# A change to a kernel

A Trainium2 kernel in raw Bass. Each change is traced through the code before it is run; then its result is given, and at the end why.

## The inputs

The reference program's inputs, by name, type and shape:

~~~text
x: float32 [2, 256, 512]
ctx_4096: float32 [2, 512, 512]
L0_attn_norm_w: float32 [512]
L0_attn_in_proj_w: float32 [18560, 512]
L0_attn_conv_w: float32 [10240, 4]
L0_attn_conv_b: float32 [10240]
L0_attn_dt_bias: float32 [128]
L0_attn_A_log: float32 [128]
L0_attn_Dp: float32 [128]
L0_attn_gnorm_w: float32 [8192]
L0_attn_out_proj_w: float32 [512, 8192]
L0_xattn_x1_scale: float32 [1]
L0_xattn_x1_zp: float32 [1]
L0_xattn_x2_scale: float32 [1]
L0_xattn_x2_zp: float32 [1]
L0_ffn_up: float32 [16, 32, 128]
L0_ffn_down: float32 [16, 128, 32]
L0_ffn_perm: int32 [512]
~~~

## The kernel

This version passes the check below. Parts that the changes do not touch are left out, as marked.

~~~python
from contextlib import ExitStack
import concourse.bass as bass
from concourse import mybir
F32 = mybir.dt.float32
F32R = mybir.dt.float32r
BF16 = mybir.dt.bfloat16
I32 = mybir.dt.int32
ALU = mybir.AluOpType
ACT = mybir.ActivationFunctionType
P = 128
BATCH, SEQ, D = 2, 256, 512
TOK = BATCH * SEQ
TT = TOK // P
DK = D // P
GROUPS, HEADS, HD = 8, 128, 64
# ... lines 16 to 18 left out
CT = GC // P
STEPS = GROUPS * CT
TAPS = 4
PAR = TAPS + 1
# ... lines 23 to 30 left out
E_RING = 4
# ... lines 32 to 38 left out
FIRST_STEPS = 4
FIRST_LOADED, FIRST_CAST = 14, 13
def wait(eng, sem, value):
    if isinstance(value, int) and value <= 0:
        return
    eng.wait_ge(sem, value)
def is_first(n):
    return isinstance(n, int) and n == 0
def is_last(n):
    return isinstance(n, int) and n == GROUPS - 1
def extra_of(n, t):
    if is_last(n):
        return None
    return {B_STEP: ("B", t), C_STEP: ("C", t)}.get(t)
def before(n):
    return n - 1
def step_tiles(n, t):
    if t == CT:
        return [(n, ("g", CT - 1))]
    extra = extra_of(n, t)
    back = (0, ("C0", 0)) if is_first(n) and t == 0 else (n, ("g", t - 1)) if t else (n - 1, ("g", CT - 1))
    return [(n, ("h", t))] + ([(n, extra)] if extra else []) + [back]
# ... lines 61 to 64 left out
def prepared_at(n, t):
    return following(n, t)[-1:] if is_first(n) and t == FIRST_STEPS else following(n, t)
# ... lines 67 to 82 left out
def conv_order(n, tile):
    if tile[0] == "B0":
        return 0
    order = [x for x in body_tiles(n) if x[0] != "g"].index(tile)
    return order + (1 if is_first(n) else LEAD_CONV)
def conv_index(n, tile):
# ... lines 89 to 94 stand in the diff
                  gnorm, quant, up, down, perm, perm_by_part, out):
    acs_dram = nc.dram_tensor("acs_rows", [HEADS, 3, BATCH, P], F32, kind="Internal").ap()
    with ExitStack() as ctx:
        def sb(name, shape, dt=F32):
            return ctx.enter_context(nc.sbuf_tensor(name, shape, dt))
        def psum(name, shape):
# ... lines 101 to 112 left out
        hid = sb("hid", [P, 4, TOK])
# ... lines 114 to 119 left out
        e = sb("e", [P, E_RING, 2, 3, BATCH, P])
# ... lines 121 to 132 left out
        curs = sb("curs", [P, 2 * CT])
# ... lines 134 to 168 left out
        ps_y = psum("ps_y", [P, 512])
        ps_t = psum("ps_t", [P, 512])
# ... lines 171 to 175 left out
        s_rows = [sem(f"rows_loaded{i}") for i in range(E_RING)]
# ... lines 177 to 188 left out
        s_gate = sem("gate_done")
        s_t = sem("turn_ready")
        s_tf = sem("turn_free")
# ... lines 192 to 198 left out
        s_z1 = sem("y_free")
        s_z = sem("z_done")
# ... lines 201 to 206 left out
        s_r = sem("rms_done")
        s_ou = sem("wo_used")
        s_oin = sem("out_half_ready")
        s_of = sem("out_added")
        s_curc = sem("conv_params")
        s_curg = sem("group_params")
        s_curs = sem("ssd_params")
# ... lines 214 to 286 left out
        up_hi, up_lo = (w[:, DK, :].rearrange("p (k m) -> p k m", k=DK) for w in (w_hi, w_lo))
        colrow = craw[0:1, :, :]
        f_hi, f_lo = h_hi, h_lo
        p_hi, p_lo = z_hi, z_lo
        gel = [gate[:, i:i + 2, :] for i in (0, 2)] + [hid[:, i:i + 2, :] for i in (0, 2)] + \
# ... lines 292 to 297 stand in the diff
            return ps_o[:, 2 * (u % 2):2 * (u % 2) + 2, :]
        def turn_bank(t):
            return feature_bank((t + 2) % TT)
        def batch_bank(b, h):
            return feature_bank((2 * b + h + 2) % TT)
        def in_batch(a, b, h):
            return a[:, 2 * h:2 * h + 2, b * SEQ:(b + 1) * SEQ]
        def two(bank):
            return bank.rearrange("p (k n) -> p k n", k=2)
# ... lines 307 to 314 left out
        def early(n, tile):
            return tile[0] == "B0" or (is_first(place(n, tile)[0]) and ring_index(n, tile) < EARLY)
# ... lines 317 to 321 left out
        def conv_dst(tile):
            if tile[0] == "h":
                return hid[:, tile[1] % 4, :]
# ... lines 325 to 329 left out
        def _(sp):
            def load_in(n, tile):
                j = tile_index(n, tile)
                wait(sp, s_lo, j - RAW_RING + 1)
# ... lines 334 to 345 left out
            def load_out(m, q):
                wait(sp, s_olo, CT * m + q - RAWO_RING + 1)
                sp.dma_start(rawo[:, q % RAWO_RING, :], w_out[bass.ds(CT * m + q, 1), :, :]
                             .rearrange("a p c -> (a p) c")).then_inc(s_rawo[q % RAWO_RING], 16)
            def load_rows(m, q):
                u = CT * m + q
                wait(sp, s_y, u - E_RING + 1)
                row = acs_dram[bass.ds(2 * u, 2), :, :, :].rearrange("h k b i -> (h k b i)")
                sp.dma_start(e[:, q % E_RING, :, :, :, :].rearrange("p h k b i -> p (h k b i)"),
                             row.partition_broadcast(P)).then_inc(s_rows[q % E_RING], 16)
            def load_context(c):
                wait(sp, s_q2, c - 1)
# ... lines 358 to 364 left out
            def step(n, t):
                if t + 1 < CT:
                    load_rows(n, t + 1)
                if t + 1 == CT and not is_last(n):
                    load_rows(n + 1, 0)
                for tile in after_following(n, t):
                    load_in(*tile)
                load_out(*lagged(n, t, 1))
                if is_last(n):
                    load_context(t)
# ... lines 375 to 392 left out
            for t in range(FIRST_STEPS, CT):
                step(0, t)
            with sp.Fori(1, GROUPS - 1) as n:
                for t in range(CT):
                    step(n, t)
            sp.dma_start(perm_row_i, perm.partition_broadcast(P)).then_inc(s_perm, 16)
            sp.dma_start(perm_col_i[:, :], perm_by_part).then_inc(s_perm, 16)
            for t in range(CT):
                step(GROUPS - 1, t)
# ... lines 402 to 410 left out
        def _(pool):
# ... lines 412 to 434 left out
            def split(j, slot):
                pool.wait_ge(s_hi, j + 1)
                wait(pool, s_in, j - W_RING + 1)
                pool.tensor_tensor(w_lo[:, slot, :], raw[:, slot, :], w_hi[:, slot, :].bitcast(F32),
                                   ALU.subtract).then_inc(s_lo, 1)
            def split_in(n, tile):
                split(tile_index(n, tile), w_slot(n, tile))
            def split_out(m, q):
                u = CT * m + q
                pool.wait_ge(s_ohi, u + 1)
                wait(pool, s_ou, u - WO_RING + 1)
                pool.tensor_tensor(wo_lo[:, q % WO_RING, :], rawo[:, q % RAWO_RING, :],
                                   wo_hi[:, q % WO_RING, :].bitcast(F32), ALU.subtract).then_inc(s_olo, 1)
            def rows_arrived(m, q):
                pool.wait_ge(s_rows[q % E_RING], 16 * (CT // E_RING * m + q // E_RING + 1))
            def mask_rows(m, q):
                for k in (0, 2):
                    d = e[:, q % E_RING, :, k, :, :]
                    last = pool.affine_select(out=d, in_=d, compare_op=ALU.is_ge, fill=MASKED, base=0,
                                              pattern=[[0, 2], [0, BATCH], [1, P]], channel_multiplier=-1)
                last.then_inc(s_msk, 1)
            def decays_off(m, q):
                u = CT * m + q
                pool.wait_ge(s_exp, 2 * u + 1)
                if q == 0:
                    pool.wait_ge(s_gm, 2 * m + 2)
                o = e[:, q % E_RING, :, 1, :, :].rearrange("p h b i -> p h (b i)")
                pool.tensor_tensor(o, o, gm[:, 1, :, :].rearrange("p b i -> p (b i)").unsqueeze(1)
                                   .broadcast_to([P, 2, BATCH * P]), ALU.mult).then_inc(s_mb, 1)
            def add_square(m, q):
                pool.wait_ge(s_sq, CT * m + q + 1)
                if q > 1:
                    pool.wait_ge(s_sqs, (CT - 1) * m + q - 1)
                pool.tensor_tensor(sqsum[:, :], sqsum[:, :], sq[:, :], ALU.add).then_inc(s_sqs, 1)
            def context_round(c):
                pool.wait_ge(s_cs, c + 1)
                pool.tensor_scalar(craw[:, c % 2, :], craw[:, c % 2, :], 255.0, MAGIC, ALU.min, ALU.add).then_inc(s_cc, 1)
            def group_rms(m):
                pool.wait_ge(s_ms, m + 1)
# ... lines 474 to 493 stand in the diff
            def mask_first(q):
                rows_arrived(0, q)
                mask_rows(0, q)
            split_first(0, 7)
            split_out(0, 0)
            split_first(7, 9)
            mask_first(0)
            mask_first(1)
            decays_off(0, 0)
# ... lines 503 to 509 stand in the diff
            for t in range(FIRST_STEPS, CT):
                step(0, t)
            with pool.Fori(1, GROUPS - 1) as n:
                for t in range(CT):
                    step(n, t)
# ... lines 515 to 526 stand in the diff
            pool.tensor_tensor(up_lo, up_raw, up_hi.bitcast(F32), ALU.subtract).then_inc(s_upl, 1)
            for k, dst in enumerate((qa, rstd)):
                for t in range(TT):
                    pool.wait_ge(s_ev, TT * k + t + 1)
                    pool.tensor_tensor(dst[:, t:t + 1], rstd[:, t:t + 1], half[:, 0, t:t + 1], ALU.pow).then_inc(s_ep, 1)
        @block.scalar
        def _(act):
            def cast(j, slot, loaded):
                act.wait_ge(s_raw[slot], loaded)
                wait(act, s_in, j - W_RING + 1)
                act.activation(w_hi[:, slot, :], raw[:, slot, :], ACT.Copy).then_inc(s_hi, 1)
            def cast_in(n, tile):
                cast(tile_index(n, tile), w_slot(n, tile), raw_count(n, tile))
            def cast_out(m, q):
                act.wait_ge(s_rawo[q % RAWO_RING], (CT // RAWO_RING * 16) * m + 16 * (q // RAWO_RING + 1))
                wait(act, s_ou, CT * m + q - WO_RING + 1)
                act.activation(wo_hi[:, q % WO_RING, :], rawo[:, q % RAWO_RING, :], ACT.Copy).then_inc(s_ohi, 1)
            def tap0(n, tile):
                act.wait_ge(s_in, tile_index(n, tile) + 1)
                if tile == ("h", 0):
                    act.wait_ge(s_curc, n + 1)
                if tile[0] == "h":
                    wait(act, s_z1, CT * n + tile[1] - 3)
                else:
                    act.wait_ge(s_sc, 2 * n + 2)
                at = param_slot(tile) * PAR
                act.activation(conv_dst(tile), in_bank(n, tile), ACT.Identity, scale=curc[:, at + 3:at + 4],
                               bias=curc[:, at + 4:at + 5]).then_inc(s_tap0, 1)
            def tanh_of(c, order, dst):
                act.wait_ge(s_taps, c + 1)
                wait(act, s_conv, c - 1)
                act.activation(th[:, order % 2, :], dst, ACT.Tanh, scale=0.5).then_inc(s_cth, 1)
            def conv_tanh(n, tile):
                tanh_of(conv_index(n, tile), conv_order(n, tile), conv_dst(tile))
            def tap0_first(tile):
                act.wait_ge(s_in, tile_index(0, tile) + 1)
                par, at = conv_par_of(tile)
                act.activation(conv_dst(tile), in_bank(0, tile), ACT.Identity, scale=par[:, at + 3:at + 4],
                               bias=par[:, at + 4:at + 5]).then_inc(s_tap0, 1)
            def gate_tanh(m, q):
                act.wait_ge(s_in, tile_index(m, ("g", q)) + 1)
                wait(act, s_gate, CT * m + q)
                act.activation(gth[:, :], in_bank(m, ("g", q)), ACT.Tanh, scale=0.5).then_inc(s_gth, 1)
            def exps(m, q):
                u = CT * m + q
                act.wait_ge(s_msk, u + 1)
                if q == 0:
                    act.wait_ge(s_curg, 2 * m + 2)
                for late in (0, 1):
                    for hh in range(2):
                        for b in range(BATCH):
                            h = 2 * q + hh
# ... lines 579 to 590 stand in the diff
                    wait(act, s_sqs, (CT - 1) * m + q - 1)
                act.activation(sqsum[:, :] if q == 0 else sq[:, :], z[:, q % 2, :], ACT.Square).then_inc(s_sq, 1)
            def context_scale(c):
                act.wait_ge(s_ctx[c % 2], 16 * (c // 2 + 1))
                act.wait_ge(s_qd, 1)
# ... lines 596 to 602 left out
                act.activation(sp_e, sp_a, ACT.Exp, scale=-1.0).then_inc(s_dta, 1)
            def dt_log():
                act.wait_ge(s_dtv, 2)
                act.activation(sp_l, sp_w, ACT.Ln).then_inc(s_dta, 1)
            def dt_inverse():
# ... lines 608 to 632 stand in the diff
            act.wait_ge(s_wdt, 16)
            act.activation(wo_hi[:, dt_slot, :], wdt_raw, ACT.Copy).then_inc(s_pa, 1)
            act.wait_ge(s_par, 16 * 8)
            act.activation(hcol[:, 2:3], hcol[:, 1:2], ACT.Exp).then_inc(s_pa, 1)
            cast_first(0, 2)
# ... lines 638 to 644 left out
            tap0(0, ("h", 0))
            dt_inverse()
            tap0_first(("C0", 0))
            conv_tanh(0, ("B0", 0))
            cast_first(6, 7)
            conv_tanh(0, ("h", 0))
            gate_tanh(0, 0)
            cast_out(0, 0)
            cast_first(7, 8)
            conv_tanh(0, ("C0", 0))
            tap0(0, ("h", 1))
            cast_first(8, 10)
            tap0(0, ("h", 2))
            conv_tanh(0, ("h", 1))
            exps(0, 0)
            gate_tanh(0, 1)
            exps(0, 1)
# ... lines 662 to 673 stand in the diff
                for t in range(CT):
                    step(n, t)
# ... lines 676 to 690 stand in the diff
            act.activation(up_hi, up_raw, ACT.Copy).then_inc(s_uph, 1)
            def norm_scale(t):
                act.wait_ge(s_aff, t + 1)
                act.activation(e1[:, t, :], res[:, t, :], ACT.Relu, scale=qa[:, t:t + 1],
                               bias=qb[:, t:t + 1]).then_inc(s_x1, 1)
# ... lines 696 to 744 left out
        def _(dve):
# ... lines 746 to 781 left out
            def start_residual(k):
                dve.tensor_scalar(res[:, k, :], res[:, k, :], resc[:, 0, k:k + 1], resc[:, 1, k:k + 1],
                                  ALU.mult, ALU.subtract).then_inc(s_res, 1)
            def dt_abs():
                dve.wait_ge(s_dt, 1)
                step_of(dve.tensor_scalar(sp_v, ps_y[:, :], hcol[:, 0:1], None, ALU.add))
# ... lines 788 to 800 left out
            def dt_scan():
                for b in range(BATCH):
                    seq = slice(b * SEQ, (b + 1) * SEQ)
                    last = dve.tensor_tensor_scan(acs[:, seq], one_row[:, seq], r1[:, seq], 0.0, ALU.mult, ALU.add)
                last.then_inc(s_dtv, 1)
            def dt_keep():
                dve.wait_ge(s_dtt, 1)
                dve.tensor_scalar(naT[:, :, :], ps_t[:, :].rearrange("p (c h) -> p c h", c=TT), -1.0, None,
                                  ALU.mult).then_inc(s_dtT, 1)
                dve.wait_ge(s_dtt, 2)
                dve.tensor_scalar(dtT[:, :, :], ps_y[:, :].rearrange("p (c h) -> p c h", c=TT), 0.5, None,
                                  ALU.mult).then_inc(s_dtT, 1)
                dve.wait_ge(s_dtT, 2)
            def skip_params():
                dve.wait_ge(s_skip, 1)
                step_of(dve.tensor_scalar(skipgn[:, :, 0:CT], ps_t[:, 0:GROUPS * CT]
# ... lines 817 to 843 left out
            def taps_of(c, dst, bank, par, at):
                dve.wait_ge(s_tap0, c + 1)
                y = dst.rearrange("p (b s) -> p b s", b=BATCH)
                src = bank.rearrange("p (b s) -> p b s", b=BATCH)
                for a in range(1, TAPS):
                    last = dve.scalar_tensor_tensor(y[:, :, a:], src[:, :, 0:SEQ - a], par[:, at + 3 - a:at + 4 - a],
# ... lines 850 to 857 left out
            def taps(n, tile):
                taps_of(conv_index(n, tile), conv_dst(tile), in_bank(n, tile), *conv_par_of(tile))
            def conv_silu(n, tile):
                silu_of(conv_index(n, tile), conv_order(n, tile), conv_dst(tile))
            def gated(m, q):
                dve.wait_ge(s_gth, CT * m + q + 1)
                dve.scalar_tensor_tensor(gate[:, q % 4, :], gth[:, :], 1.0, in_bank(m, ("g", q)), ALU.add, ALU.mult)\
                   .then_inc(s_gate, 1)
            def turned(m, q):
                u = CT * m + q
                dve.wait_ge(s_t, u + 1)
                wait(dve, s_y, u - 1)
                dve.tensor_tensor(
                    hdt[:, q % 2, :, :].rearrange("p c (h d) -> p c h d", h=2),
                    ps_t[:, :].rearrange("p (c h d) -> p c h d", c=TT, h=2),
                    dtg[:, :, 2 * q:2 * q + 2].unsqueeze(3).broadcast_to([P, TT, 2, HD]),
                    ALU.mult).then_inc(s_tf, 1)
            def masked_first_half(n):
                wait(dve, s_mb, CT * n)
                wait(dve, s_ma, CT * n)
                dve.wait_ge(s_sc, 2 * n + 1)
                src = ps_t[:, :].rearrange("p (b i) -> p b i", b=BATCH)
                dve.tensor_scalar(gm[:, 0:2, :, :].rearrange("p k b i -> p b k i"),
                                  src.rearrange("p b (k i) -> p b k i", k=2), 0.25, None, ALU.mult).then_inc(s_gm, 1)
            def masked_second_half(n):
                dve.wait_ge(s_sc, 2 * n + 2)
                dve.tensor_scalar(gm[:, 2, :, :].rearrange("p b i -> p (b i)"), ps_y[:, 0:BATCH * P], 0.25, None,
                                  ALU.mult).then_inc(s_gm, 1)
            def decays_diagonal(m, q):
                u = CT * m + q
                dve.wait_ge(s_exp, 2 * u + 2)
                if q == 0:
                    dve.wait_ge(s_gm, 2 * m + 2)
                a = e[:, q % E_RING, :, 0::2, :, :].rearrange("p h k b i -> p h k (b i)")
                g = gm[:, 0::2, :, :].rearrange("p k b i -> p k (b i)").unsqueeze(1)\
                    .broadcast_to([P, 2, 2, BATCH * P])
                dve.tensor_tensor(a, a, g, ALU.mult).then_inc(s_ma, 1)
            def conv_params(n):
                dve.wait_ge(s_tap0, LEAD_CONV + NCONV * n)
                dve.wait_ge(s_taps, LEAD_CONV + NCONV * n)
                dve.tensor_copy(curc[:, :], convp[:, bass.ds(n, 1), :].rearrange("p a c -> p (a c)"))\
                   .then_inc(s_curc, 1)
                dve.wait_ge(s_curc, n + 1)
            def group_params(n):
                wait(dve, s_exp, 2 * CT * n)
                wait(dve, s_tf, CT * n)
                dve.tensor_copy(dtg[:, :, :], dtT[:, :, bass.ds(n * GH, GH)]).then_inc(s_curg, 1)
                dve.tensor_copy(nag[:, :, :], naT[:, :, bass.ds(n * GH, GH)]).then_inc(s_curg, 1)
                dve.wait_ge(s_curg, 2 * n + 2)
            def ssd_params(m):
                wait(dve, s_zhi, CT * m)
                wait(dve, s_zlo, CT * m)
# ... lines 910 to 921 stand in the diff
                u = CT * m + q
                dve.wait_ge(s_zhi, u + 1)
                wait(dve, s_ou, u - 3)
                dve.scalar_tensor_tensor(z_lo[:, q % 4, :], z[:, q % 2, :], curs[:, CT + q:CT + q + 1],
                                         z_hi[:, q % 4, :].bitcast(F32), ALU.mult, ALU.subtract).then_inc(s_zlo, 1)
            def mean_square(m):
                dve.wait_ge(s_ss, m + 1)
                dve.tensor_scalar(ssum[:, :], ps_t[:, 0:TT], 1.0 / (4 * GC), EPS, ALU.mult, ALU.add)\
                   .then_inc(s_ms, 1)
# ... lines 931 to 967 stand in the diff
            dt_w()
            taps(0, ("B0", 0))
            taps(0, ("h", 0))
            dt_sum()
            dt_scan()
            conv_silu(0, ("B0", 0))
            taps(0, ("C0", 0))
            dt_keep()
            conv_silu(0, ("h", 0))
            gated(0, 0)
            conv_silu(0, ("C0", 0))
            taps(0, ("h", 1))
            group_params(0)
            masked_first_half(0)
            taps(0, ("h", 2))
            conv_silu(0, ("h", 1))
            masked_second_half(0)
            turned(0, 0)
# ... lines 986 to 999 stand in the diff
            dve.wait_ge(s_res, TT)
            with dve.Fori(1, GROUPS - 1) as n:
                for t in range(CT):
                    step(n, t)
            quant_params()
# ... lines 1005 to 1018 stand in the diff
            z_low(last_m, CT - 1)
            mean_square(last_m)
            one_hot(3)
            def variance(t, eps, scale):
                dve.wait_ge(s_v, chain[0])
# ... lines 1024 to 1029 left out
            def first_statistics(t):
                dve.wait_ge(s_of, TT * last_m + t + 1)
# ... lines 1032 to 1075 left out
            dve.wait_ge(s_r, GROUPS)
            dve.wait_ge(s_oin, 1)
            add_output(0)
            add_output(1)
# ... lines 1080 to 1083 left out
            dve.wait_ge(s_ou, STEPS)
            add_output(2)
# ... lines 1086 to 1090 left out
            add_output(3)
# ... lines 1092 to 1133 left out
        def _(pe):
# ... lines 1135 to 1140 left out
            for _ in range(WARM):
                pe.matmul(ps_y[:, 0:P], ident[:, :], ident[:, :], start=True, stop=True)
# ... lines 1143 to 1148 left out
            for k in range(DK):
                pe.wait_ge(s_nlo, k + 1)
                cols = slice(k * P, (k + 1) * P)
                last = split3(ps_y[:, :], (wo_hi[:, dt_slot, cols], wo_lo[:, dt_slot, cols]),
# ... lines 1153 to 1156 left out
            pe.matmul(ps_t[:, 0:GROUPS * CT], sel[:, :], d2[:, :], start=True, stop=True).then_inc(s_skip, 1)
            def project_tile(j, slot, bank):
                pe.wait_ge(s_lo, j + 1)
                for k in range(DK):
                    cols = slice(k * P, (k + 1) * P)
                    last = split3(bank, (w_hi[:, slot, cols], w_lo[:, slot, cols]), (h_hi[:, k, :], h_lo[:, k, :]),
                                  k == 0, k == DK - 1)
                last.then_inc(s_in, 1)
            def bank_taken_from(n, tile):
# ... lines 1166 to 1168 left out
                back = i - (EARLY if is_first(b) and i < EARLY + 2 else 2)
                if is_first(b) and back < LEAD:
# ... lines 1171 to 1174 left out
                if kind == ("g", CT - 1):
                    pe.wait_ge(s_gate, CT * c)
                elif kind[0] == "g":
                    pe.wait_ge(s_gate, CT * c + kind[1] + 1)
                else:
                    pe.wait_ge(s_taps, conv_index(c, kind) + 1)
            def project(n, tile):
                bank_taken_from(n, tile)
                project_tile(tile_index(n, tile), w_slot(n, tile), in_bank(n, tile))
            def dt_turn():
                pe.wait_ge(s_dtv, 3)
                pe.wait_ge(s_v, 2 * TT + 8)
                for part, bank in ((acs, ps_t), (dt_h, ps_y)):
                    for t in range(TT):
                        last = pe.transpose(bank[:, t * P:(t + 1) * P], part[:, t * P:(t + 1) * P], ident[:, :])
                    last.then_inc(s_dtt, 1)
# ... lines 1191 to 1199 stand in the diff
                    last = pe.transpose(ps_t[:, c * P:(c + 1) * P], hid[:, q % 4, c * P:(c + 1) * P], ident[:, :])
                last.then_inc(s_t, 1)
            def scores(n):
                pe.wait_ge(s_conv, LEAD_CONV + NCONV * n + (1 if is_first(n) else 0))
# ... lines 1204 to 1216 stand in the diff
                                     start=True, stop=True)
                last.then_inc(s_sc, 1)
            def outputs(m, q):
                u = CT * m + q
# ... lines 1221 to 1229 stand in the diff
                        for hh in range(2):
# ... lines 1231 to 1251 stand in the diff
                    for part in (sqsum, sq):
                        last = pe.matmul(ps_t[:, t:t + 1], part[:, t * P:(t + 1) * P], ones[:, :],
                                         start=(part is sqsum), stop=(part is sq))
                last.then_inc(s_ss, 1)
            def out_tile(m, q):
                u = CT * m + q
                pe.wait_ge(s_zlo, u + 1)
                pe.wait_ge(s_olo, u + 1)
                if is_first(m) and q == 0:
                    pe.wait_ge(s_taps, conv_index(0, ("h", 2)) + 1)
                    pe.wait_ge(s_gate, 1)
                for t in range(TT):
                    cols = slice(t * P, (t + 1) * P)
                    if q == 0:
                        wait(pe, s_of, TT * m - TT + t + 1)
                    last = split3(out_bank(t), (z_hi[:, q % 4, cols], z_lo[:, q % 4, cols]),
                                  (wo_hi[:, q % WO_RING, :], wo_lo[:, q % WO_RING, :]), q == 0, q == CT - 1)
                    if is_last(m) and q == CT - 1 and t == 1:
                        last.then_inc(s_oin, 1)
                last.then_inc(s_ou, 1)
# ... lines 1272 to 1286 stand in the diff
            project_first(0, 5)
            dt_turn()
            project_first(5, 7)
            scores(0)
            project_first(7, 8)
            turn(0, 0)
            turn(0, 1)
            outputs(0, 0)
# ... lines 1295 to 1301 stand in the diff
                for t in range(CT):
                    step(n, t)
# ... lines 1304 to 1316 stand in the diff
                    pe.matmul(bank, ones_b[:, :], q2[:, 0, :], start=True, stop=True, skip_group_check=True)
            def column_product(b):
                for t in (2 * b, 2 * b + 1):
                    pe.wait_ge(s_of, TT * last_m + t + 1)
                    pe.matmul(out_bank(t), negrow[:, :], colrow[:, b, :], start=True, stop=False,
# ... lines 1322 to 1343 left out
            def turn_features(t):
# ... lines 1345 to 1348 left out
                for k in range(DK):
                    at = (k % 2) * SEQ + (t % 2) * P
                    last = pe.transpose(batch_bank(b, k // 2)[:, at:at + P], e1[:, t, k * P:(k + 1) * P], ident[:, :])
                if t % 2:
                    last.then_inc(s_ft, 1)
            def take_half(b, h):
                pe.wait_ge(s_tp, 2 * DK)
                pe.wait_ge(s_flo, 2 * b + 2)
                seq = slice(b * SEQ, (b + 1) * SEQ)
                for i in range(2):
                    k = 2 * h + i
                    for d in range(DK):
                        for part in (f_hi, f_lo):
                            last = pe.matmul(batch_bank(b, h)[:, i * SEQ:(i + 1) * SEQ], take[:, d, k * P:(k + 1) * P],
# ... lines 1363 to 1365 left out
            def up_unit(b, kk, jj):
# ... lines 1367 to 1370 left out
                wait(pe, s_gl, u - 1)
                seq = slice(b * SEQ, (b + 1) * SEQ)
                for i in range(2):
                    for w, p in ((up_hi, p_hi), (up_hi, p_lo), (up_lo, p_hi)):
                        for j in (2 * jj, 2 * jj + 1):
                            r, k = slice(FD * j, FD * (j + 1)), 2 * kk + i
                            last = pe.matmul(ps_o[:, j, i * SEQ:(i + 1) * SEQ], w[r, k, :], p[r, k, seq],
                                             start=(w is up_hi and p is p_hi), stop=(w is up_lo), skip_group_check=True)
                last.then_inc(s_up, 1)
            def down_half(b, kk):
                pe.wait_ge(s_gl, unit_of(b, kk, 1) + 1)
                for i in range(2):
                    for j in range(4):
                        last = pe.matmul(batch_bank(b, kk)[FD * j:FD * (j + 1), i * SEQ:(i + 1) * SEQ],
                                         down_sb[:, 4 * (2 * kk + i) + j, :],
                                         gel[unit_of(b, kk, j // 2)][:, j % 2, i * SEQ:(i + 1) * SEQ],
# ... lines 1387 to 1398 left out
            pe.wait_ge(s_gate, STEPS)
# ... lines 1400 to 1405 left out
            keep_busy(ps_t[:, :], WARM_A)
            pe.wait_ge(s_z1, STEPS)
# ... lines 1408 to 1447 left out
def lay_out(np, i):
    w = np.asarray(i["L0_attn_in_proj_w"])
    bcn = GROUPS * P
    def tiles(rows):
        r = rows.reshape(-1, P, DK, P)
        return r.transpose(0, 3, 2, 1)
    gate_t = tiles(w[:INNER])
    hid_t = tiles(w[INNER:2 * INNER])
    b_t = tiles(w[2 * INNER:2 * INNER + bcn])
    c_t = tiles(w[2 * INNER + bcn:2 * INNER + 2 * bcn])
# ... lines 1458 to 1463 left out
    stream.append(gate_t[STEPS - 1])
    w_in = np.stack(stream).reshape(-1, P, DK * P)
    w_dt = tiles(w[2 * INNER + 2 * bcn:]).reshape(P, DK * P)
    w_out = np.asarray(i["L0_attn_out_proj_w"]).T.reshape(STEPS, P, D)
# ... lines 1468 to 1490 left out
def kernel(**inputs):
# ... lines 1492 to 1504 left out
    return r.results[0]["out_x"].reshape(BATCH, SEQ, D)
~~~

## The check

Each version is built for the chip and then run in the instruction-level simulator with its race detector on. The run must end, and the outputs must be finite and agree with the reference within bounds. A version can fail by a data race, a semaphore race, a deadlock, NaN or inf, wrong values, a read of memory that it has not written, or a refusal by the build. The simulator fills memory that was never written with NaN and refuses most reads of bytes that still belong to an earlier tile. The race detector takes semaphore waits and drains, with what follows from them, as order. Queue order serves between TensorE's matmuls and transposes, except in the row-tile case below; on another engine it does not order a compute instruction's write after an earlier compute instruction's read, whatever the distance. It also counts as data races, when nothing orders them, two engines on one PSUM bank and 32-partition quadrant, reads included; two matmuls from different row tiles of one tiling mode into one bank and quadrant; and two Pool instructions in which different Q7 cores both read or both write the same 16 partitions, the cores being counted from each operand's start partition. A wait on an engine's compute instruction covers its earlier compute instructions. Most reads of SBUF or PSUM bytes last written under another tensor's name are refused, padding included.

## Change 1, to the kernel above

~~~diff
--- before.py
+++ after.py
@@ -89,6 +89,9 @@
     return NCONV * n + conv_order(n, tile)
 def param_slot(tile):
     return {"B": 0, "C": 1, "B0": 0, "C0": 1}.get(tile[0], 2 + tile[1])
+def lagged_h(n, t):
+    m, q = lagged(n, t, 1)
+    return m, ("h", q)
 def lagged(n, t, lag):
     return (n, t - lag) if t >= lag else (n - 1, t - lag + CT)
 def decoder_layer(nc, x, ctx_in, w_in, w_dt, w_out, conv_first, conv_par, norm_w, dt_bias, a_log, d_skip,
@@ -292,6 +295,8 @@
             [e_flat[:, i:i + 2, :] for i in (4, 6, 8)] + [bc[:, :, :]]
         def out_bank(t):
             return ps_o[:, t, :]
+        def y_bank(q):
+            return ps_t[:, :] if q % 2 else ps_y[:, :]
         def feature_bank(k):
             return (ps_in[:, 0, :], ps_in[:, 1, :], ps_y[:, :], ps_t[:, :])[k]
         def up_banks(u):
@@ -474,20 +479,30 @@
                 pool.tensor_tensor(rgrp[:, :], ssum[:, :], half[:, 0, :], ALU.pow).then_inc(s_r, 1)
             def step(n, t):
                 tiles = prepared_at(n, t)
-                decays_off(*lagged(n, t, 2))
-                if t == 3:
+                m, q = lagged(n, t, 3)
+                rows_arrived(*lagged(n, t, 1))
+                if t % 2 == 0:
+                    decays_off(*lagged(n, t, 2))
+                    mask_rows(*lagged(n, t, 1))
+                    for tile in tiles[:-1]:
+                        split_in(*tile)
+                    decays_off(*lagged(n, t, 1))
+                    if q:
+                        add_square(m, q)
+                    split_in(*tiles[-1])
+                    split_out(*lagged(n, t, 2))
+                else:
+                    split_out(*lagged(n, t, 2))
+                    mask_rows(*lagged(n, t, 1))
+                    for tile in tiles[:-1]:
+                        split_in(*tile)
+                    if q:
+                        add_square(m, q)
+                    split_in(*tiles[-1])
+                if t == 3 and not is_first(n):
                     group_rms(n - 1)
-                for tile in tiles[:-1]:
-                    split_in(*tile)
-                rows_arrived(n, t)
-                split_in(*tiles[-1])
-                m, q = lagged(n, t, 3)
-                if q:
-                    add_square(m, q)
-                mask_rows(n, t)
                 if is_last(n) and t >= 1:
                     context_round(t - 1)
-                split_out(*lagged(n, t, 2))
             def split_first(lo, hi):
                 for tile in first_stream()[lo:hi]:
                     split_in(0, tile)
@@ -503,7 +518,6 @@
             split_first(9, 10)
             decays_off(0, 1)
             mask_first(2)
-            mask_first(3)
             split_first(10, 12)
             split_out(0, 1)
             split_first(12, FIRST_CAST)
@@ -515,12 +529,14 @@
             for t in range(CT):
                 step(GROUPS - 1, t)
             last_m = GROUPS - 1
+            rows_arrived(last_m, CT - 1)
             decays_off(last_m, CT - 2)
-            add_square(last_m, CT - 3)
+            mask_rows(last_m, CT - 1)
             split_out(last_m, CT - 2)
             decays_off(last_m, CT - 1)
+            add_square(last_m, CT - 3)
+            split_out(last_m, CT - 1)
             add_square(last_m, CT - 2)
-            split_out(last_m, CT - 1)
             context_round(CT - 1)
             group_rms(last_m)
             pool.wait_ge(s_uph, 1)
@@ -579,12 +595,14 @@
                             a = e[:, q % E_RING, hh, 2, b, :] if late else e[:, q % E_RING, hh, 0:2, b, :]
                             last = act.activation(a, a, ACT.Exp, bias=nag[:, 2 * b + late, h:h + 1])
                     last.then_inc(s_exp, 1)
-            def z_high_and_square(m, q):
+            def z_high(m, q):
                 u = CT * m + q
                 act.wait_ge(s_z, u + 1)
                 wait(act, s_ou, u - 3)
                 act.activation(z_hi[:, q % 4, :], z[:, q % 2, :], ACT.Copy,
                                scale=curs[:, CT + q:CT + q + 1]).then_inc(s_zhi, 1)
+            def square(m, q):
+                act.wait_ge(s_z, CT * m + q + 1)
                 if q == 0:
                     wait(act, s_ss, m)
                 else:
@@ -608,25 +626,42 @@
                 act.preload_act_table(ACT.Exp)
                 act.wait_ge(s_dta, 2)
                 act.activation(sp_r, sp_l, ACT.Exp, scale=-1.0).then_inc(s_dta, 1)
-            def step(n, t):
-                tiles = prepared_at(n, t)
-                extra, earlier = extra_of(n, t), extra_of(n, t - 1)
-                gate_tanh(*lagged(n, t, 2))
-                for tile in tiles:
-                    cast_in(*tile)
-                if earlier:
-                    conv_tanh(n, earlier)
-                cast_out(*lagged(n, t, 2))
+            def context(n, t):
                 if is_last(n) and t >= 2:
                     context_keep(t - 2)
                 if is_last(n) and t >= 1:
                     context_scale(t - 1)
-                tap0(n, ("h", t))
-                exps(*lagged(n, t, 1))
-                conv_tanh(n, ("h", t))
-                if extra:
-                    tap0(n, extra)
-                z_high_and_square(*lagged(n, t, 2))
+            def step(n, t):
+                tiles = prepared_at(n, t)
+                extra, earlier = extra_of(n, t), extra_of(n, t - 1)
+                if t % 2 == 0:
+                    for tile in tiles[:-1]:
+                        cast_in(*tile)
+                    tap0(n, ("h", t))
+                    cast_out(*lagged(n, t, 2))
+                    if extra:
+                        tap0(n, extra)
+                    exps(*lagged(n, t, 1))
+                    conv_tanh(n, ("h", t))
+                    square(*lagged(n, t, 3))
+                    cast_in(*tiles[-1])
+                    gate_tanh(*lagged(n, t, 1))
+                    context(n, t)
+                    z_high(*lagged(n, t, 2))
+                else:
+                    if earlier:
+                        conv_tanh(n, earlier)
+                    tap0(n, ("h", t))
+                    z_high(*lagged(n, t, 2))
+                    gate_tanh(*lagged(n, t, 1))
+                    square(*lagged(n, t, 3))
+                    for tile in tiles[:-1]:
+                        cast_in(*tile)
+                    exps(*lagged(n, t, 1))
+                    conv_tanh(n, ("h", t))
+                    cast_in(*tiles[-1])
+                    cast_out(*lagged(n, t, 2))
+                    context(n, t)
             def cast_first(lo, hi):
                 for tile in first_stream()[lo:hi]:
                     cast_in(0, tile)
@@ -662,12 +697,14 @@
             tap0(0, ("h", 3))
             cast_first(10, 12)
             conv_tanh(0, ("h", 2))
-            z_high_and_square(0, 0)
+            z_high(0, 0)
+            square(0, 0)
             exps(0, 2)
             cast_out(0, 1)
             cast_first(12, FIRST_CAST)
             conv_tanh(0, ("h", 3))
-            z_high_and_square(0, 1)
+            z_high(0, 1)
+            gate_tanh(0, 2)
             for t in range(FIRST_STEPS, CT):
                 step(0, t)
             with act.Fori(1, GROUPS - 1) as n:
@@ -676,15 +713,17 @@
             for t in range(CT):
                 step(GROUPS - 1, t)
             last_m = GROUPS - 1
-            gate_tanh(last_m, CT - 2)
             exps(last_m, CT - 1)
+            square(last_m, CT - 3)
+            cast_out(last_m, CT - 2)
             context_keep(CT - 2)
-            cast_out(last_m, CT - 2)
-            z_high_and_square(last_m, CT - 2)
             gate_tanh(last_m, CT - 1)
             cast_out(last_m, CT - 1)
             context_scale(CT - 1)
-            z_high_and_square(last_m, CT - 1)
+            z_high(last_m, CT - 2)
+            square(last_m, CT - 2)
+            z_high(last_m, CT - 1)
+            square(last_m, CT - 1)
             context_keep(CT - 1)
             act.wait_ge(s_ffw, 32)
             act.wait_ge(s_in, NIN * GROUPS)
@@ -910,12 +949,14 @@
                 dve.tensor_copy(curs[:, :], skipgn[:, bass.ds(m, 1), :].rearrange("p a c -> p (a c)"))\
                    .then_inc(s_curs, 1)
                 dve.wait_ge(s_curs, m + 1)
-            def skip_and_gate(m, q):
+            def skip(m, q):
                 u = CT * m + q
                 dve.wait_ge(s_y, u + 1)
                 wait(dve, s_sq, u - 1)
-                dve.scalar_tensor_tensor(z[:, q % 2, :], hid[:, q % 4, :], curs[:, q:q + 1], ps_y[:, :],
+                dve.scalar_tensor_tensor(z[:, q % 2, :], hid[:, q % 4, :], curs[:, q:q + 1], y_bank(q),
                                          ALU.mult, ALU.add).then_inc(s_z1, 1)
+            def gate_out(m, q):
+                u = CT * m + q
                 dve.wait_ge(s_z1, u + 1)
                 dve.tensor_tensor(z[:, q % 2, :], z[:, q % 2, :], gate[:, q % 4, :], ALU.mult).then_inc(s_z, 1)
             def z_low(m, q):
@@ -931,37 +972,51 @@
             def add_output(t):
                 dve.scalar_tensor_tensor(res[:, t, :], out_bank(t), rgrp[:, t:t + 1], res[:, t, :],
                                          ALU.mult, ALU.add).then_inc(s_of, 1)
+            def add_outputs(n):
+                dve.wait_ge(s_r, n)
+                dve.wait_ge(s_ou, CT * n)
+                for k in range(TT):
+                    add_output(k)
             def step(n, t):
                 extra, earlier = extra_of(n, t), extra_of(n, t - 1)
-                if t == 0:
-                    conv_params(n)
-                decays_diagonal(*lagged(n, t, 2))
-                gated(*lagged(n, t, 2))
-                if t == 2:
-                    ssd_params(n)
-                if t == 1:
-                    group_params(n)
-                if earlier:
-                    conv_silu(n, earlier)
-                if t == 3:
-                    dve.wait_ge(s_r, n)
-                    dve.wait_ge(s_ou, CT * n)
-                    for k in range(TT):
-                        add_output(k)
-                turned(*lagged(n, t, 1))
-                taps(n, ("h", t))
-                if is_first(n):
-                    start_residual(t - FIRST_STEPS)
-                skip_and_gate(*lagged(n, t, 2))
-                if extra:
-                    taps(n, extra)
-                conv_silu(n, ("h", t))
-                z_low(*lagged(n, t, 2))
-                if t == 1:
-                    masked_first_half(n)
-                    masked_second_half(n)
-                if t == 2:
-                    mean_square(n - 1)
+                if t % 2 == 0:
+                    if t == 0:
+                        conv_params(n)
+                    gated(*lagged(n, t, 2))
+                    if t == 2:
+                        ssd_params(n)
+                    if t == 4 and not is_first(n):
+                        add_outputs(n)
+                    turned(*lagged(n, t, 2))
+                    decays_diagonal(*lagged(n, t, 2))
+                    conv_silu(*lagged_h(n, t))
+                    taps(n, ("h", t))
+                    if extra:
+                        taps(n, extra)
+                    turned(*lagged(n, t, 1))
+                    decays_diagonal(*lagged(n, t, 1))
+                    skip(*lagged(n, t, 2))
+                    gate_out(*lagged(n, t, 2))
+                    gated(*lagged(n, t, 1))
+                    skip(*lagged(n, t, 1))
+                    gate_out(*lagged(n, t, 1))
+                else:
+                    if t == 1:
+                        group_params(n)
+                    conv_silu(*lagged_h(n, t))
+                    if earlier:
+                        conv_silu(n, earlier)
+                    taps(n, ("h", t))
+                    if is_first(n):
+                        start_residual(t - FIRST_STEPS - 1)
+                        start_residual(t - FIRST_STEPS)
+                    if t == 1:
+                        masked_first_half(n)
+                        masked_second_half(n)
+                    if t == 3:
+                        mean_square(n - 1)
+                    z_low(*lagged(n, t, 3))
+                    z_low(*lagged(n, t, 2))
             dt_abs()
             skip_params()
             ssd_params(0)
@@ -986,14 +1041,14 @@
             decays_diagonal(0, 0)
             gated(0, 1)
             decays_diagonal(0, 1)
-            skip_and_gate(0, 0)
+            skip(0, 0)
+            gate_out(0, 0)
             turned(0, 1)
             conv_silu(0, ("h", 2))
             z_low(0, 0)
             taps(0, ("h", 3))
-            skip_and_gate(0, 1)
-            turned(0, 2)
-            conv_silu(0, ("h", 3))
+            skip(0, 1)
+            gate_out(0, 1)
             z_low(0, 1)
             for t in range(FIRST_STEPS, CT):
                 step(0, t)
@@ -1005,14 +1060,18 @@
             for t in range(CT):
                 step(GROUPS - 1, t)
             last_m = GROUPS - 1
+            gated(last_m, CT - 2)
+            turned(last_m, CT - 2)
             decays_diagonal(last_m, CT - 2)
-            gated(last_m, CT - 2)
+            conv_silu(last_m, ("h", CT - 1))
             turned(last_m, CT - 1)
-            skip_and_gate(last_m, CT - 2)
             decays_diagonal(last_m, CT - 1)
+            skip(last_m, CT - 2)
+            gate_out(last_m, CT - 2)
+            skip(last_m, CT - 1)
+            gated(last_m, CT - 1)
+            gate_out(last_m, CT - 1)
             z_low(last_m, CT - 2)
-            gated(last_m, CT - 1)
-            skip_and_gate(last_m, CT - 1)
             one_hot(0)
             one_hot(1)
             one_hot(2)
@@ -1191,9 +1250,12 @@
             def turn(m, q):
                 u = CT * m + q
                 pe.wait_ge(s_conv, conv_index(m, ("h", q)) + 1)
-                wait(pe, s_tf, u)
-                if q == 1 or q == 0 and is_first(m):
+                if q % 2:
+                    pe.wait_ge(s_tf, u)
+                elif q == 0:
                     pe.wait_ge(s_gm, 2 * m + 1)
+                else:
+                    pe.wait_ge(s_z1, u)
                 if q == 2:
                     wait(pe, s_ms, m)
                 for c in range(TT):
@@ -1204,13 +1266,12 @@
                 if is_first(n):
                     pe.wait_ge(s_dtT, 2)
                 else:
-                    pe.wait_ge(s_tf, CT * n + 1)
+                    pe.wait_ge(s_z1, CT * n)
                 for b in range(BATCH):
                     at = b * SEQ
                     last = pe.matmul(ps_t[:, at:at + SEQ], bc[:, 0, at:at + P], bc[:, 1, at:at + SEQ],
                                      start=True, stop=True)
                 last.then_inc(s_sc, 1)
-                wait(pe, s_z1, CT * n)
                 for b in range(BATCH):
                     at = b * SEQ + P
                     last = pe.matmul(ps_y[:, b * P:(b + 1) * P], bc[:, 0, at:at + P], bc[:, 1, at:at + P],
@@ -1221,9 +1282,11 @@
                 pe.wait_ge(s_tf, u + 1)
                 pe.wait_ge(s_ma, u + 1)
                 pe.wait_ge(s_mb, u + 1)
-                wait(pe, s_z1, u)
+                if q % 2 == 0:
+                    wait(pe, s_z1, u - 1)
                 if q == 0:
                     pe.wait_ge(s_gm, 2 * m + 2)
+                bank = y_bank(q)
                 for b in range(BATCH):
                     at = b * SEQ
                     for half_seq in range(2):
@@ -1231,21 +1294,21 @@
                             rows_ = slice(HD * hh, HD * (hh + 1))
                             w = hdt[:, q % 2, 2 * b + half_seq, HD * hh:HD * (hh + 1)]
                             if half_seq == 0:
-                                last = pe.matmul(ps_y[rows_, at:at + SEQ], w, e[:, q % E_RING, hh, 0:2, b, :],
+                                last = pe.matmul(bank[rows_, at:at + SEQ], w, e[:, q % E_RING, hh, 0:2, b, :],
                                                  start=True, stop=False, skip_group_check=True)
                             else:
-                                last = pe.matmul(ps_y[rows_, at + P:at + SEQ], w, e[:, q % E_RING, hh, 2, b, :],
+                                last = pe.matmul(bank[rows_, at + P:at + SEQ], w, e[:, q % E_RING, hh, 2, b, :],
                                                  start=False, stop=True, skip_group_check=True)
                 last.then_inc(s_y, 1)
             def token_sums(m):
-                pe.wait_ge(s_tf, CT * (m + 1) + 2)
+                pe.wait_ge(s_z1, CT * (m + 1) + 2)
                 pe.wait_ge(s_sqs, (CT - 1) * (m + 1))
                 for t in range(TT):
                     last = pe.matmul(ps_t[:, t:t + 1], sqsum[:, t * P:(t + 1) * P], ones[:, :],
                                      start=True, stop=True)
                 last.then_inc(s_ss, 1)
             def last_token_sums():
-                pe.wait_ge(s_tf, STEPS)
+                pe.wait_ge(s_z1, STEPS)
                 pe.wait_ge(s_sqs, (CT - 1) * GROUPS - 1)
                 pe.wait_ge(s_sq, STEPS)
                 for t in range(TT):
@@ -1272,15 +1335,22 @@
             def step(n, t):
                 tiles = step_tiles(n, t)
                 project(*tiles[0])
-                turn(*lagged(n, t, 1))
-                outputs(*lagged(n, t, 2))
-                for tile in tiles[1:]:
-                    project(*tile)
-                if t == 1:
-                    scores(n)
-                if t == 2:
-                    token_sums(n - 1)
-                out_tile(*lagged(n, t, 3))
+                if t % 2 == 0:
+                    for tile in tiles[1:-1]:
+                        project(*tile)
+                    out_tile(*lagged(n, t, 4))
+                    turn(*lagged(n, t, 1))
+                    project(*tiles[-1])
+                    outputs(*lagged(n, t, 2))
+                    outputs(*lagged(n, t, 1))
+                else:
+                    if t == 3:
+                        token_sums(n - 1)
+                    project(*tiles[-1])
+                    if t == 1:
+                        scores(n)
+                    out_tile(*lagged(n, t, 4))
+                    turn(*lagged(n, t, 1))
             def project_first(lo, hi):
                 for tile in first_stream()[lo:hi]:
                     project(0, tile)
@@ -1295,7 +1365,6 @@
             project_first(8, 9)
             outputs(0, 1)
             turn(0, 2)
-            out_tile(0, 0)
             for t in range(FIRST_STEPS, CT):
                 step(0, t)
             with pe.Fori(1, GROUPS - 1) as n:
@@ -1304,13 +1373,14 @@
             for t in range(CT):
                 step(GROUPS - 1, t)
             last_m = GROUPS - 1
+            out_tile(last_m, CT - 4)
             turn(last_m, CT - 1)
+            project(last_m, ("g", CT - 1))
             outputs(last_m, CT - 2)
-            project(last_m, ("g", CT - 1))
             outputs(last_m, CT - 1)
             out_tile(last_m, CT - 3)
+            out_tile(last_m, CT - 2)
             last_token_sums()
-            out_tile(last_m, CT - 2)
             out_tile(last_m, CT - 1)
             def keep_busy(bank, count):
                 for _ in range(count):
~~~

### Trace

1. Hunks in diff order.
 - `lagged_h`: a helper giving the h tile of lag 1.
 - `y_bank(q)`: odd q go to `ps_t`, even q stay in `ps_y`.
 - Pool `step`: even and odd forms. `mask_rows` moves to lag 1, `decays_off` runs in pairs at even t, and `split_out` sits last at even t and first at odd t (`e`, `wo_lo`, `s_msk`, `s_mb`, `s_olo`, `s_ohi`).
 - Pool prologue: `mask_first(3)` is removed. The epilogue gains `rows_arrived` and `mask_rows(last_m, CT - 1)`.
 - ACT: `z_high_and_square` is split into `z_high` and `square`. `step` gets even and odd forms, with `cast_out` before `exps` at even t and after it at odd t (`s_exp`, `s_ohi`, `s_gth`, `s_sq`).
 - ACT prologue and epilogue: reordered, with `gate_tanh(0, 2)` added.
 - DVE: `skip` and `gate_out` are split, `add_outputs` moves to t = 4, and even steps do two units (`ps_y`, `ps_t`, `z`, `gate`, `s_z1`, `s_z`, `s_tf`).
 - PE: waits of `turn`, `scores`, `outputs` and the token sums change; `step` gets two forms, with `out_tile` at lag 4.

2. Constants. GROUPS = 8, HEADS = 128 and HD = 64 give 16 heads of 64 per group, so 1024 rows and CT = 8, STEPS = 64. The first group enters `step` at t = 4.

3. PSUM, first group. Can `turn` overwrite an output in `ps_t`? `outputs(0, 1)` writes `ps_t` after `pe.wait_ge(s_tf, u + 1)`, that is s_tf >= 2, so `turned(0, 1)` has read it. `turn(0, 2)` takes the even branch, `pe.wait_ge(s_z1, u)` with u = 2, so `skip(0, 1)` has read the bank. `turn(0, 3)` waits s_tf >= 3. These close.

4. PSUM, middle group. `scores(n)` waits s_z1 >= 8n, so every skip of the previous group has read both banks. `turn(n, 0)` waits s_gm >= 2n+1, after `masked_first_half` read `ps_t`. `outputs(n, 0)` waits s_gm >= 2n+2 for `ps_y`, and `outputs(n, 2)` waits s_z1 >= 8n+1, after `skip(n, 0)`. `token_sums(n-1)` at t = 3 waits s_z1 >= 8n+2, after `skip(n, 1)`, and `turn(n, 2)` waits `s_ms`. The bank moves close on these lines.

5. Rings of four. `tap0(h, t)` waits s_z1 >= 8n+t-3. Even step t-2 ran skips t-4 and t-3, so both parities are satisfied. For `gate`, `gate_tanh(u)` waits s_gate >= u. A wait on `gated(u-1)` covers the earlier DVE `gate_out(u-4)`, which closes the write after read.

6. Masks. The prologue now masks rows 0, 1 and 2, so s_msk = 3. Pool step 4 runs `mask_rows(*lagged(0, 4, 1))` = row 3, giving 4. The epilogue adds row 7 of the last group, so each row is masked once. `decays_off` covers 0 and 1 in the prologue, 2 and 3 at t = 4, 4 and 5 at t = 6, and 6 and 7 at the next t = 0. The counts agree.

7. Even step t = 4 across Pool and ACT. Pool: `decays_off(2)` needs s_exp >= 5, and `exps(0, 2)` in the ACT prologue raises it to 6. Then `mask_rows(3)`, splits, `decays_off(3)` needing s_exp >= 7, more splits, and last `split_out(2)` needing s_ohi >= 3. ACT: casts, `tap0(h4)`, `cast_out(2)`, then `exps(3)` waiting s_msk >= 4. The mask stands before the `decays_off` that needs the exponentials. Pool's `split_out(2)` comes after the mask, and ACT's `cast_out(2)` comes before the exps. No cycle here.

8. Odd step t = 5 across the same two engines. Pool's order is `rows_arrived(0, 4)`, then `split_out(*lagged(n, t, 2))` = `split_out(0, 3)`, and only then `mask_rows(*lagged(n, t, 1))` = `mask_rows(0, 4)`. `split_out` opens with `pool.wait_ge(s_ohi, u + 1)`, with u = 3: s_ohi >= 4.

9. Who raises s_ohi to 4? The only printed increment is in `cast_out`, `.then_inc(s_ohi, 1)`. The prologue has `cast_out(0, 0)` and `cast_out(0, 1)`, and ACT step 4 does `cast_out(0, 2)`, giving 3. The weight cast into `wo_hi[:, dt_slot, :]` raises `s_pa`, not `s_ohi`. The fourth increment is `cast_out(0, 3)`, which in the odd branch stands after `exps(*lagged(n, t, 1))`, `conv_tanh(n, ("h", t))` and `cast_in(*tiles[-1])`.

10. Can ACT reach it? `exps(0, 4)` begins with `act.wait_ge(s_msk, u + 1)`, u = 4: s_msk >= 5. Step 6 counted s_msk at 4 after Pool step 4. The fifth increment is the `last.then_inc(s_msk, 1)` of `mask_rows(0, 4)`, which stands behind Pool's blocked `split_out(0, 3)`. Pool waits for ACT's `cast_out(0, 3)`; ACT waits for Pool's `mask_rows(0, 4)`.

11. Could a queue issue past its wait and break the cycle? The Trainium skill describes the ACT and GpSimd queues as strict FIFO, and an instruction waits for semaphore readiness in its queue, so a later instruction on neither engine runs ahead. Could an omitted prologue line have run a cast ahead? ACT lines 638 to 644 are left out, but the unit casts 0 and 1 are printed after them and unit 2 is step 4's. The `u + 1` count also matches one cast per unit. Had the whole stream been one ahead, the printed `cast_out(*lagged(n, t, 2))` would repeat a unit. The cycle stands.

12. In a middle group, at t = 3 and n = 1, Pool's `split_out(1, 1)` needs s_ohi >= 10. ACT's tenth cast is behind `exps(1, 2)`, which needs s_msk >= 11, whose mask is behind that split. Every odd step has the same cycle, so ring depth and timing cannot avoid it.

13. Remaining places, briefly. DVE odd steps do `z_low(t-3)` and `z_low(t-2)`. `z_high(t-3)` ran in ACT's even step t-1 and `z_high(t-2)` runs before the odd `exps`, so these need nothing from the blocked part. `out_tile` at lag 4 at t = 6 needs s_olo >= 3, from `split_out(2)`. `add_outputs` at t = 4 waits s_r and s_ou, whose sources precede it. No other certain fault was found.

14. Weighing. Accesses before step 5 of group 0 appear ordered by the waits in steps 3 to 6. The Pool and ACT cycle at t = 5 is certain on every schedule and is met in the first group, before any output. The forecast is a hang: Pool in `split_out(0, 3)` on s_ohi >= 4, ACT in `exps(0, 4)` on s_msk >= 5.

Verdict before the run: it deadlocks (chance of passing: 2 in 100).

### Result

The version deadlocked.

~~~text
DeadlockException: Deadlock detected!
simulate(): machine quiescent with 46 timeline(s) still parked — deadlock:
  core 0 I-126: parked on SemWait { wait: SyncWait { sync_type: semaphore, id: 121, ant_name: Some("w_lo_done"), wait_mode: sem_ge_imm, wait_value: Some(15), wait_reg: None }, receive_overhead_ns: 0 }
  core 0 I-1440: parked on SemWait { wait: SyncWait { sync_type: semaphore, id: 136, ant_name: Some("rows_masked"), wait_mode: sem_ge_imm, wait_value: Some(5), wait_reg: None }, receive_overhead_ns: 8 }
  core 0 I-2599: parked on SemWait { wait: SyncWait { sync_type: semaphore, id: 137, ant_name: Some("exp_done"), wait_mode: sem_ge_imm, wait_value: Some(10), wait_reg: None }, receive_overhead_ns: 7 }
[cut]
~~~

## Trying a fix

Steps 8 to 10 of the trace found this cycle. The message's `rows_masked` >= 5 is `exps(0, 4)`. `exp_done` >= 10 is `decays_diagonal(0, 4)`, and `w_lo_done` >= 15 is a PE projection, both downstream. Moving `split_out` to the odd branch's end matches ACT's order.

~~~diff
--- before.py
+++ after.py
@@ -493,5 +493,4 @@
                     split_out(*lagged(n, t, 2))
                 else:
-                    split_out(*lagged(n, t, 2))
                     mask_rows(*lagged(n, t, 1))
                     for tile in tiles[:-1]:
@@ -500,4 +499,5 @@
                         add_square(m, q)
                     split_in(*tiles[-1])
+                    split_out(*lagged(n, t, 2))
                 if t == 3 and not is_first(n):
                     group_rms(n - 1)
~~~

The mask now precedes every Pool wait on work behind the odd `exps`, and `split_out` follows in the order of ACT's casts. `out_tile` needs that split only two steps later, and all counts stay. `s_ou` and `s_olo` still order the slots. The remaining risk is a race or a second cycle that the early hang hid, or one through the left-out rings; none shows in the printed waits. Chance of passing: 82 in 100.

The patched version failed with a data race.

~~~text
RaceCondition: Single-core race (core 0)
READ(gate) without proper synchronization with prior op WRITE(gate) which is DVE instruction #840, but this READ is only synchronized with DVE instructions through #839.
Prior Instruction I-3317 : DVE TensorScalarPtr wait:S[gate_tanh_done]>=64 out=[dt.float32@gate_set+1536:[[2048, 128], [1, 512]]] in=[dt.float32@gth_set:[[512, 128], [1, 512]], 1, dt.float32@ps_in_set+512:[[1024, 128], [1, 512]]] op0=AluOpType.add reverse0=False op1=AluOpType.mult reverse1=False apply_transpose=False is_tensor_scalar_addr=False is_scalar_tensor_tensor=True is_tensor_tensor_scan=False negate_second_output=False  update:S[gate_done]++1
[cut]
~~~

### A second try, on top of the first

The first try's cause held: the deadlock is gone, and a race that it hid now shows. Both sides are on DVE. The prior one, I-3317, is the 64th `gated`, writing `gate` slot 3 behind `gate_tanh_done` >= 64; the unwaited read is the `gate` operand of `gate_out(last_m, CT - 1)`. That call waits `s_z1` >= 64, which `skip(last_m, CT - 1)` raises. The change's epilogue puts `gated(last_m, CT - 1)` after that skip, so the wait covers DVE only through #839, the skip, and misses #840. A repair can put the write before an instruction that the read waits for. Swapping the two calls does so with no new wait and restores the order of the even step, where `gated` already precedes `skip`. The prologue's order is sound too.

~~~diff
--- before.py
+++ after.py
@@ -1069,6 +1069,6 @@
             skip(last_m, CT - 2)
             gate_out(last_m, CT - 2)
+            gated(last_m, CT - 1)
             skip(last_m, CT - 1)
-            gated(last_m, CT - 1)
             gate_out(last_m, CT - 1)
             z_low(last_m, CT - 2)
~~~

The wait for `s_z1` >= 64 in `gate_out` now covers the last `gated` as an earlier DVE instruction. No count changes. The new risk is a cycle: `gated` needs ACT's last `gate_tanh`, whose printed predecessors are the last exps, `square`, `cast_out` and `context_keep`, and PE's projection before the outputs; none needs the last skip. The left-out tail may still hide a race, in reused buffers or banks. Chance of passing: 84 in 100.

The patched version passed the check.

The passing run confirms that moving `split_out` behind `mask_rows` in the odd branch, together with the swap of the last `gated` and `skip`, clears both faults; the patched version was not run on a chip. No run tested the swap alone. Both moves cure, with no new wait. Given up are the odd step's early `split_out` and the chance for the last `skip` to run before ACT's last `gate_tanh`. No other printed place needs mending. The first try's reading of `w_lo_done` >= 15 as a PE projection is not borne out: I-126 is numbered far below ACT's I-1440 and DVE's I-2599, and PE's block is written last, so it is most likely SP's `load_in`, which waits through `wait(sp, s_lo, j - RAW_RING + 1)`. It is downstream all the same, because the fifteenth split stands behind Pool's blocked `split_out(0, 3)`.

## Why change 1 failed

The deadlock rule comes from the code: a cycle is certain when each of two in-order engines waits for an increment that stands behind the other's wait. Before the change, ACT's `cast_out` stood before `exps`, and Pool's `split_out` stood after `mask_rows`. The Trainium skill on TensorE makes the ACT and GpSimd queues strict FIFO, so a chip would hang too; this was not run.

The race has a second rule: a wait on an engine's compute instruction covers that one and its earlier compute instructions, so a write issued after it stays uncovered even on the same engine. The Trainium skill on VectorE likewise says that the DRAIN between Vector instructions does not make a same-engine read after a write safe. Before the change, the last `gated` stood before `skip_and_gate`, so the wait inside that call covered it.

The trace in hindsight. The forecast was right. Steps 8 to 10 decided it, and the first message confirms it.

Step 5 is false in "Even step t-2 ran skips t-4 and t-3, so both parities are satisfied": for odd t, step t-2 is odd and runs no skip; skip t-4 runs in even step t-3.

Step 7 is false in listing "casts, tap0(h4)" and "splits" after the mask: at t = 4 of group 0 `prepared_at` returns one tile, so `tiles[:-1]` is empty and the only cast and split come later.

Step 11 leaned on ACT lines left out; the first result settles that no extra cast ran ahead.

Step 13 missed the second fault in "No other certain fault was found": the race in the DVE epilogue, which the deadlocked run never reached.

To carry over. When a change reorders two engines' steps by parity, lay each parity's order side by side and check that neither engine waits for an increment which the other issues only after waiting for one that the first issues behind its own wait. Then check the epilogue as well: a wait on an instruction covers a write of the same engine only if the write stands no later than that instruction.
